# A change to a kernel

A Trainium2 kernel in raw Bass. Each change is traced through the code before it is run; then its result is given, and at the end why.

## The inputs

From the reference program:

~~~python
kernel_name = 'mk_vit_tower_d1_tok_img768_r4_cbe535'
~~~

The reference program's inputs, by name, type and shape:

~~~text
x: float32 [64, 3, 224, 224]
L0_tok_decode_weights: float32 [196, 192, 256]
L0_tok_decode_biases: float32 [196, 192]
L0_tok_merge_weights: float32 [196, 3]
L0_tok_merge_biases: float32 [196]
L0_attn_Wq: float32 [192, 768]
L0_attn_Wk: float32 [192, 768]
L0_attn_Wv: float32 [192, 384]
L0_attn_Wg: float32 [192, 384]
L0_attn_Wo: float32 [384, 192]
L0_attn_gn_weight: float32 [384]
L0_attn_gn_bias: float32 [384]
L0_ffn_switch_w: float32 [192, 8]
L0_ffn_switch_b: float32 [8]
L0_ffn_w1: float32 [8, 192, 768]
L0_ffn_b1: float32 [8, 768]
L0_ffn_w2: float32 [8, 768, 192]
L0_ffn_b2: float32 [8, 192]
~~~

## The kernel

This version passes the check below. Parts that the changes do not touch are left out, as marked.

~~~python
from contextlib import ExitStack
import numpy as np
import concourse.bass as bass
from concourse import mybir
ALU = mybir.AluOpType
ACT = mybir.ActivationFunctionType
AX = mybir.AxisListType
F32 = mybir.dt.float32
I32 = mybir.dt.int32
U32 = mybir.dt.uint32
BF16 = mybir.dt.bfloat16
B = 64
C = 3
N = 196
PD = 256
D = 192
H = 6
DQK = 128
DV = 64
E = 8
F = 768
HALF = N // 2
KC = PD // 128
DC = 96
ND = D // DC
NP = H // 2
NT = 2 * B
PAIRS = B // 2
TOKENS = B * N
CAP = int(1.25 * TOKENS / E)
EPS = 1e-5
RING = 7
# ... lines 33 to 38 stand in the diff
SLOTS = 4
NG += -NG % SLOTS
ROW = D + 4
EMPTY = 16384.0
PSTEPS = 28
ISTEPS = 14
TRIES = 2 * SLOTS - 1
PROUNDS = PSTEPS // TRIES
EARLY = PROUNDS + ISTEPS // TRIES
ROUNDS_OF_GROUPS = NG // SLOTS
FIXES = -(-EARLY * SLOTS // (ROUNDS_OF_GROUPS - EARLY))
assert FIXES <= SLOTS and FIXES * (ROUNDS_OF_GROUPS - EARLY) == EARLY * SLOTS
def constants():
    f = np.float32
    pos = np.arange(N, dtype=f)
    half = DQK // 2
    inv = (f(1.0) / f(10000.0) ** (np.arange(half, dtype=f) / f(half))).astype(f)
    angle = pos[:, None] * inv[None, :]
    zeta = (np.arange(half, dtype=f) + f(half)) / f(DQK)
    cos_t = np.zeros((128, 2, N), f)
    sin_t = np.zeros((128, 2, N), f)
    for k, sign in enumerate((1.0, -1.0)):
        decay = zeta[None, :] ** (f(sign) * pos[:, None] / f(512.0))
        c = (np.cos(angle) * decay).T.astype(f)
        s = (np.sin(angle) * decay).T.astype(f)
        cos_t[:, k] = np.concatenate([c, c])
        sin_t[:, k] = np.concatenate([-s, s])
    gam = np.array([1.0 - 2.0 ** (-(5 + h)) for h in range(H)], dtype=f)
    diff = pos[:, None] - pos[None, :]
    dm = gam[:, None, None] ** np.maximum(diff, 0)[None] * (diff >= 0).astype(f)[None]
    row = np.maximum(dm.sum(-1, keepdims=True), 1e-6)
    dm = (dm / np.sqrt(row) * DQK ** -0.5).astype(f)
    dmt = dm.transpose(2, 0, 1)
    mask = np.concatenate([dmt[:HALF], dmt[HALF:, :, HALF:]], axis=2)
    blk = np.zeros((128, 128), f)
    blk[:64, :64] = blk[64:, 64:] = 1.0 / 64
    steps = np.zeros((PSTEPS + ISTEPS,), f)
    steps[:PSTEPS] = 0.5 ** np.arange(1, PSTEPS + 1)
    steps[PSTEPS:] = 2.0 ** np.arange(ISTEPS - 1, -1, -1)
    tid = (np.arange(NT)[None, :] * HALF + np.arange(HALF)[:, None]).astype(f)
    NK = -(-TOKENS // G)
    fill = np.zeros((128, 2 * ROW), f)
    fill[:, ROW - 1] = fill[:, 2 * ROW - 1] = EMPTY
    regs = (np.arange(E) * REGION).astype(f)
    return {
        "c_cos": cos_t.reshape(128, -1), "c_sin": sin_t.reshape(128, -1),
        "c_mask": np.ascontiguousarray(mask).reshape(HALF, -1),
        "c_block": blk, "c_ident": np.eye(128, dtype=f),
        "c_before": np.triu(np.ones((HALF, HALF), f), 1),
        "c_steps": np.broadcast_to(steps, (HALF, PSTEPS + ISTEPS)).copy(),
        "c_tid": tid,
        "c_region": np.broadcast_to(regs, (HALF, E)).copy(),
        "c_expert": np.broadcast_to(np.tile(np.arange(E, dtype=f), 4), (HALF, 4 * E)).copy(),
        "c_fill": fill,
        "c_sizes": np.broadcast_to(np.arange(NK, dtype=f) * G, (E, NK)).reshape(1, -1).copy(),
        "c_upto": np.tril(np.ones((E, E), f)).reshape(1, -1),
        "c_group": np.arange(NG, dtype=f).reshape(1, -1),
    }
class Chain:
    def __init__(self, eng, sem):
        self.eng, self.sem, self.n, self.off = eng, sem, 0, None
    def now(self):
        return self.n if self.off is None else self.off + self.n
# ... lines 102 to 108 left out
    def link(self, ins, alone=None):
        self.n += 1
        ins.then_inc(self.sem, 1)
        wait = self.eng.wait_ge(self.sem, self.now())
        if alone is not None:
            wait.then_inc(alone, 1)
def later(r):
    return not isinstance(r, int) or r > 0
# ... lines 117 to 125 left out
def tokenize(nc, a, h_dram, bias_dram, xT):
    with ExitStack() as ctx:
        def sb(name, shape, dt=F32):
            return ctx.enter_context(nc.sbuf_tensor("tok_" + name, shape, dt))
        def sem(name):
            return ctx.enter_context(nc.semaphore(name))
# ... lines 132 to 145 left out
        ident = sb("ident", [128, 128])
# ... lines 147 to 151 left out
        banks = [ctx.enter_context(nc.psum_tensor(f"tok{i}", [128, 512], F32)) for i in range(8)]
# ... lines 153 to 157 left out
        h_out = [sem(f"tok_h_out{s}") for s in range(RING)]
# ... lines 159 to 165 left out
        block = ctx.enter_context(nc.Block())
        @block.sync
        def _(sp):
# ... lines 169 to 172 left out
            def load(j, s):
                sp.dma_start(patches[:, s], a["patches"][bass.ds(j, 1)].rearrange("o p x -> (o p) x")).then_inc(pair_in[s], 16)
            def load_bias(j, s):
                sp.dma_start(brow[:, s], bias_dram[bass.ds(j, 1)]).then_inc(brow_in[s], 16)
            def store(j, s):
                sp.dma_start(h_dram[bass.ds(j, 1)].rearrange("o u b f -> (o u b) f"), hs[:, s]).then_inc(h_out[s], 16)
            load(0, 0)
            sp.dma_start(ident[:], a["c_ident"]).then_inc(const_in, 16)
# ... lines 181 to 197 left out
            for s in range(RING):
                sp.wait_ge(h_out[s], 16 * ROUNDS)
# ... lines 200 to 204 left out
        def _(act):
            act.wait_ge(const_in, 32)
            act.wait_ge(setup, 2)
            def scale_first_channel(r, s):
                act.wait_ge(pair_in[s], r * 16 + 16)
                for u in range(2):
                    ins = act.activation(mix[:, s, u], pix[:, s, u, 0], ACT.Copy,
                                         scale=mwb[:, bass.ds(r * (RING * 2 * C) + (s * 2 + u) * C, 1)])
                ins.then_inc(scaled, 1)
            def copy_h(r, s):
                act.wait_ge(multiplied, r * RING + (s + 1))
                if later(r):
                    act.wait_ge(h_out[s], r * 16)
# ... lines 218 to 221 left out
            def copy_xt(r, s):
                act.wait_ge(turned, r * RING + (s + 1))
                for c in range(ND):
                    src = banks[TB[s]][0:DC, c * 128:(c + 1) * 128].rearrange("p (u b) -> p u b", u=2)
                    dst = xT.rearrange("p b c (u i) -> p c u b i", u=2)[:, c, :, :, bass.ds(r * RING + s, 1)]
                    ins = act.activation(dst.rearrange("p u b o -> p u (b o)"), src, ACT.Copy)
                ins.then_inc(xt_copied, 1)
            def step(r, s):
                scale_first_channel(r, s)
                if later(r) or s >= 1:
                    copy_h(*before(r, s, 1))
                if later(r) or s >= 2:
                    root(*before(r, s, 2))
                if later(r) or s >= 4:
# ... lines 236 to 248 left out
        def _(dve):
# ... lines 250 to 258 left out
            def merge_channels(r, s):
                dve.wait_ge(scaled, r * RING + (s + 1))
                for c in range(1, C):
                    for u in range(2):
                        ins = dve.scalar_tensor_tensor(
                            out=mix[:, s, u], in0=pix[:, s, u, c],
                            scalar=mwb[:, bass.ds(r * (RING * 2 * C) + (s * 2 + u) * C + c, 1)],
# ... lines 266 to 280 left out
            def step(r, s):
                merge_channels(r, s)
                if later(r) or s >= 1:
                    count(*before(r, s, 1))
                if later(r) or s >= 2:
# ... lines 286 to 297 left out
        def _(pe):
            pe.wait_ge(const_in, 32)
            pe.wait_ge(setup, 2)
            def product(r, s):
                pe.wait_ge(mixed, r * RING + (s + 1))
                if later(r) or s >= back(HB, s):
# ... lines 304 to 312 left out
            def turn(r, s):
                pe.wait_ge(normed, r * RING + (s + 1))
                if later(r) or s >= back(TB, s):
                    pe.wait_ge(xt_copied, r * RING + (s + 1 - back(TB, s)))
                for c in range(ND):
                    ins = pe.transpose(banks[TB[s]][0:DC, c * 128:(c + 1) * 128], xn[:, s, c * DC:(c + 1) * DC], ident[:])
                ins.then_inc(turned, 1)
            def step(r, s):
                product(r, s)
                if later(r) or s >= 3:
# ... lines 323 to 331 left out
class Plan:
    def __init__(self, ctx, nc, a):
        def sb(name, shape, dt=F32):
            return ctx.enter_context(nc.sbuf_tensor("plan_" + name, shape, dt))
# ... lines 336 to 353 left out
def plan_groups(dve, chain, plan, over, below, past, count, groups):
# ... lines 355 to 367 left out
    chain.link(dve.tensor_scalar(valid[:], g_e[:], float(E), float(G), ALU.is_lt, ALU.mult))
# ... lines 369 to 373 left out
def attend(nc, a, h_dram, z_dram, xT, prob, count, groups):
    with ExitStack() as ctx:
        def sb(name, shape, dt=F32):
            return ctx.enter_context(nc.sbuf_tensor("att_" + name, shape, dt))
        def sem(name):
            return ctx.enter_context(nc.semaphore(name))
        wq = sb("wq", [DC, ND, H * DQK])
        wk = sb("wk", [DC, ND, H * DQK])
        wv = sb("wv", [DC, ND, H * DV])
        wg = sb("wg", [DC, ND, H * DV])
# ... lines 384 to 386 left out
        sw = sb("sw", [DC, ND, E])
# ... lines 388 to 392 left out
        ident = sb("ident2", [128, 128])
        earlier = sb("earlier", [HALF, HALF])
        ones = sb("ones2", [HALF, HALF])
        tid = sb("tid", [HALF, NT])
        plan = Plan(ctx, nc, a)
        expert = sb("expert", [HALF, 4, E])
        x = sb("x", [DC, 2, ND, N])
# ... lines 400 to 417 left out
        xf = sb("xf", [HALF, 4, D])
        xfT = sb("xfT", [DC, 2, ND, N])
# ... lines 420 to 428 left out
        qk_bank = [ctx.enter_context(nc.psum_tensor(f"qk{i}", [128, 512], F32)) for i in range(3)]
        s_bank = [ctx.enter_context(nc.psum_tensor(f"s{i}", [128, 512], F32)) for i in range(2)]
        o_bank = ctx.enter_context(nc.psum_tensor("o_bank", [128, 512], F32))
        ma = ctx.enter_context(nc.psum_tensor("ma", [128, 512], F32))
        mb = ctx.enter_context(nc.psum_tensor("mb", [128, 512], F32))
        v_weights_in, qk_weights_in, weights_in = sem("v_weights_in"), sem("qk_weights_in"), sem("weights_in")
# ... lines 435 to 446 left out
        xf_ready, xf_turned, xfT_copied = sem("xf_ready"), sem("xf_turned"), sem("xfT_copied")
# ... lines 448 to 452 left out
        block = ctx.enter_context(nc.Block())
        qk_loads = [(wq, "Wq"), (wk, "Wk"), (cos_t, "c_cos"), (sin_t, "c_sin")]
        loads = [(wg, "Wg"), (wo, "Wo"), (gnw, "gn_w"), (gnb, "gn_b"),
                 (sw, "sw"), (swb, "sb"), (mask, "c_mask"),
                 (block64, "c_block"), (ident, "c_ident"), (earlier, "c_before"), (tid, "c_tid"),
# ... lines 458 to 461 left out
        def mark_empty(queue, experts_of_queue):
            queue.wait_ge(plan_in, 16 * len(plan.loads))
            queue.wait_ge(ends_ready, 1)
            for e in experts_of_queue:
                end = queue.value_load(plan.ends[0:1, e:e + 1], min_val=0, max_val=ZROWS - G)
                queue.dma_start(z_dram[bass.ds(end, G)].rearrange("(t p) f -> p t f", t=2), plan.fill[:]).then_inc(filled, 16)
        @block.sync
        def _(sp):
            def load_x(b, i):
                sp.dma_start(x[:, i], xT[:, bass.ds(b, 1)].rearrange("p o c n -> p (o c) n")).then_inc(x_in[i], 16)
            def load_residual(p):
                for i in range(2):
                    sp.dma_start(hres[:, i * 2:i * 2 + 2],
                                 h_dram[:, :, bass.ds(p * 2 + i, 1)].rearrange("q t i f -> q t (i f)")).then_inc(res_in, 16)
# ... lines 476 to 478 left out
            for k, (t, name) in enumerate(qk_loads + loads):
                dst = t[:] if len(t.shape) == 2 else t[:].rearrange("p x y -> p (x y)")
                src = a[name] if len(a[name].shape) == 2 else a[name].rearrange("p x y -> p (x y)")
                sp.dma_start(dst, src).then_inc(qk_weights_in if k < len(qk_loads) else weights_in, 16)
# ... lines 483 to 501 left out
        def _(pe):
            pe.wait_ge(v_weights_in, 16)
            def product(out, lhs, rhs):
                for c in range(ND):
                    ins = pe.matmul(out, lhs(c), rhs(c), start=(c == 0), stop=(c == ND - 1))
# ... lines 507 to 522 left out
            def project(p, i, n):
                b = p * 2 + i
                if later(b) or n >= 3:
# ... lines 526 to 532 left out
            def scores(p, i, hp):
                b = p * 2 + i
                pe.wait_ge(qk_rotated, b * 6 + (2 * hp + 2))
                for j in range(2):
                    h = 2 * hp + j
                    if later(b) or h >= 2:
# ... lines 539 to 543 left out
            def outputs(p, i, hp):
                b = p * 2 + i
                pe.wait_ge(s_decayed, b * 6 + (2 * hp + 2))
                if later(b) or hp >= 1:
                    pe.wait_ge(o_copied, b * 3 + hp)
                for j in range(2):
                    h = 2 * hp + j
                    at = slice(j * DV, (j + 1) * DV)
                    pe.matmul(o_bank[at, 0:N], v[:, i, 0, h * DV:(h + 1) * DV], sm[:, h, 0:N], start=True, stop=False)
                    ins = pe.matmul(o_bank[at, HALF:N], v[:, i, 1, h * DV:(h + 1) * DV], sm[:, h, N:N + HALF],
# ... lines 554 to 569 left out
            def turn(tail, i, *free):
# ... lines 571 to 573 left out
                for c in range(ND):
                    for t in range(2):
                        ins = pe.transpose(bank[0:DC, c * N + t * HALF:c * N + (t + 1) * HALF],
                                           xf[:, i * 2 + t, c * DC:(c + 1) * DC], ident[0:HALF, 0:HALF])
                ins.then_inc(xf_turned, 1)
            def logits(tail):
                pe.wait_ge(xfT_copied, tail * 2 + 2)
                for t in range(4):
                    for c in range(ND):
                        ins = pe.matmul(ma[0:HALF, t * E:(t + 1) * E],
                                        xfT[:, t // 2, c, t % 2 * HALF:(t % 2 + 1) * HALF], sw[:, c],
                                        start=(c == 0), stop=(c == ND - 1))
# ... lines 586 to 593 left out
            def finish(p, i, hp, what):
                if i == 1:
                    what(p, 0, hp)
                elif later(p):
                    what(p - 1, 1, hp)
            def first_image(p, par):
                b = p * 2
                tail, routing = later(p), later(p) and later(p - 1)
# ... lines 602 to 608 left out
                if not tail:
                    pe.wait_ge(weights_in, ALL_IN)
# ... lines 611 to 634 left out
            def second_image(p, par):
                b = p * 2 + 1
                tail, routing = later(p), later(p) and later(p - 1)
# ... lines 638 to 680 left out
        def _(act):
            def copy_outputs(p, par, i, hp):
                act.wait_ge(o_made, (p * 2 + i) * 3 + (hp + 1))
                if i == 0 and hp == 0 and later(p) and later(p - 1):
                    act.wait_ge(wo_made, (p - 1) * 2)
                act.activation(cc[:, par, i, hp], o_bank[:, 0:N], ACT.Copy).then_inc(o_copied, 1)
            def copy_xfT(tail, i):
                act.wait_ge(xf_turned, tail * 2 + (i + 1))
                act.activation(xfT[:, i].rearrange("p c n -> p (c n)"), (mb, ma)[i][0:DC, 0:ND * N],
                               ACT.Copy).then_inc(xfT_copied, 1)
# ... lines 691 to 693 left out
            def swap(b, n):
                act.wait_ge(qk_made, b * 6 + (n + 1))
                if later(b) or n >= 3:
# ... lines 697 to 705 left out
            def half_tanh(p, par, i, part):
                act.wait_ge(g_made, (p * 2 + i) * 2 + (part + 1))
                if later(p) and later(p - 1):
# ... lines 709 to 718 left out
            def finish(p, par, i, hp):
                if i == 1:
                    copy_outputs(p, par, 0, hp)
                elif later(p):
                    copy_outputs(p - 1, 1 - par, 1, hp)
            def image(p, par, i):
                b = p * 2 + i
                routing = i == 0 and later(p) and later(p - 1)
# ... lines 727 to 736 left out
                if i == 1 and later(p):
# ... lines 738 to 769 left out
        def _(pool):
            def rotate(b, n):
# ... lines 772 to 775 left out
                if later(b):
                    pool.wait_ge(s_made, b * 6 - (4 - n // 2 * 2))
                pool.tensor_tensor(rot[:, n], straight[:, n % 3], swapped[:, n % 3], ALU.add).then_inc(qk_rotated, 1)
            def dispatch(tail):
                pool.wait_ge(slots_ready, tail + 1).then_inc(alone, 1)
                for t in range(4):
                    pool.indirect_dma_start(z_dram, bass.IndirectOffsetOnAxis(ap=slot_i[:, t:t + 1], axis=0),
                                            row[:, t], None).then_inc(rows_out, 16)
            def pair(p):
                for n in range(2 * NP):
                    rotate(p * 2, n)
                if later(p) and later(p - 1):
# ... lines 788 to 799 left out
        def _(dve):
# ... lines 801 to 834 left out
            def straighten(p, i, n):
                b = p * 2 + i
                dve.wait_ge(qk_swapped, b * 6 + (n + 1))
                if later(b) or n >= 3:
# ... lines 839 to 841 left out
            def decay(p, i, hp):
                b = p * 2 + i
                for j in range(2):
                    h = 2 * hp + j
                    dve.wait_ge(s_made, b * 6 + (h + 1))
                    if later(b):
# ... lines 848 to 861 left out
            def add_residual(tail, i):
                if i == 0:
                    dve.wait_ge(res_in, tail * 32 + 32)
                    if later(tail):
                        dve.wait_ge(rows_out, tail * 64)
                dve.wait_ge(wo_made, tail * 2 + (i + 1))
                at = slice(i * 2, i * 2 + 2)
                dve.tensor_tensor(row[:, at, 0:D], (ma, mb)[i][0:HALF, 0:2 * D].rearrange("p (t f) -> p t f", t=2),
                                  hres[:, at], ALU.add).then_inc(res_added, 1)
# ... lines 871 to 878 left out
            def second_layernorm(tail):
# ... lines 880 to 883 left out
                for t in range(4):
                    ins = dve.tensor_scalar(xf[:, t], row[:, t, 0:D], lmv[:, t, 0:1], ly[:, t:t + 1],
# ... lines 886 to 894 left out
            def route_tokens(tail):
# ... lines 896 to 906 left out
                dve.tensor_tensor(prob.rearrange("p e t -> p t e")[:, bass.ds(tail * 4, 4), :], chosen[:, 0:4],
                                  row[:, :, D + 2:D + 3].broadcast_to(wide), ALU.mult)
                chain.link(dve.tensor_copy(row[:, :, D + 3], tid[:, bass.ds(tail * 4, 4)]))
# ... lines 910 to 918 left out
            def first_image(p, par):
                tail, routing = later(p), later(p) and later(p - 1)
# ... lines 921 to 924 left out
                else:
                    dve.wait_ge(weights_in, ALL_IN)
# ... lines 927 to 946 left out
            def second_image(p, par):
                tail = later(p)
                straighten(p, 1, 0)
                straighten(p, 1, 1)
                decay(p, 0, 2)
                gates(p, par, 1)
                if tail:
                    gate_outputs(p - 1, 1 - par)
                straighten(p, 1, 2)
                straighten(p, 1, 3)
                output_statistics(p, par, 0)
                if tail:
                    add_residual(p - 1, 0)
                decay(p, 1, 0)
                straighten(p, 1, 4)
                if tail:
                    add_residual(p - 1, 1)
                straighten(p, 1, 5)
                decay(p, 1, 1)
                if tail:
                    row_statistics(p - 1)
                    second_layernorm(p - 1)
            def pair(p, par):
                first_image(p, par)
                second_image(p, par)
            pair(0, 0)
            pair(1, 1)
            with dve.Fori(1, PAIRS // 2) as r:
                chain.enter(r - 1, PER_ROUND)
                for par in range(2):
                    pair(r * 2 + par, par)
            chain.leave(PAIRS // 2 - 1)
            decay(PAIRS - 1, 1, 2)
            shift_logits(PAIRS - 2)
            route_tokens(PAIRS - 2)
            output_statistics(PAIRS - 1, 1, 1)
            prepare_statistics()
            read_group_statistics(PAIRS - 1)
            scale_groupnorm(PAIRS - 1)
            place_tokens(PAIRS - 2)
            gate_outputs(PAIRS - 1, 1)
            for i in range(2):
                add_residual(PAIRS - 1, i)
            row_statistics(PAIRS - 1)
            second_layernorm(PAIRS - 1)
            shift_logits(PAIRS - 1)
            route_tokens(PAIRS - 1)
            place_tokens(PAIRS - 1)
            dve.memset(plan.ends[:, E:E + 1], E * REGION)
            dve.tensor_copy(plan.ends[:, 0:E], count[0:1]).then_inc(ends_ready, 1)
            dve.wait_ge(plan_in, 16 * len(plan.loads))
            scratch = [straight[0:1, i].rearrange("p j n -> p (j n)") for i in range(2)]
            scratch.append(swapped[0:1].rearrange("p i j n -> p (i j n)"))
            plan_groups(dve, chain, plan,
                        scratch[0][:, 0:E * plan.NK].rearrange("p (e k) -> p e k", e=E),
                        scratch[1][:, 0:E * E].rearrange("p (e k) -> p e k", e=E),
                        scratch[2][:, 0:NG * E].rearrange("p (g e) -> p g e", e=E), count, groups)
PER_ROUND = 96
def experts(nc, a, z_dram, limits_dram, prob, groups, out):
    with ExitStack() as ctx:
        def sb(name, shape, dt=F32):
            return ctx.enter_context(nc.sbuf_tensor("ffn_" + name, shape, dt))
        def sem(name):
# ... lines 1010 to 1023 stand in the diff
        y = sb("y", [128, S, T, D])
        token = sb("token", [128, S, T], U32)
        above = sb("above", [128, S, T])
        same = sb("same", [128, S, T])
        mine = sb("mine", [128, S, T])
        rest = sb("rest", [128, S, T])
        ident = sb("ident", [128, 128])
        fix_rows = sb("fix_rows", [128, FIXES, T, ROW])
        fix_lim = sb("fix_lim", [128, FIXES, 2])
        fix_kept = sb("fix_kept", [128, FIXES, T])
        fix_same = sb("fix_same", [128, FIXES, T])
        fix_xf = sb("fix_xf", [128, FIXES, T, D])
        fix_y = sb("fix_y", [128, FIXES, T, D])
        fix_token = sb("fix_token", [128, FIXES, T], U32)
        steps = sb("steps", [HALF, PSTEPS + ISTEPS])
        tid = sb("tid", [HALF, NT])
        ones = sb("ones", [HALF, HALF], BF16)
        hit = sb("hit", [HALF, E, NT], BF16)
        twos = sb("twos", [HALF, E, NT // 2], BF16)
        fours = sb("fours", [HALF, E, NT // 4], BF16)
        unlike = sb("unlike", [HALF, E, NT])
        late = sb("late", [HALF, E, NT])
        hits = sb("hits", [HALF, E])
        limit = sb("limit", [HALF, E, 2])
        trial = sb("trial", [HALF, E])
# ... lines 1049 to 1056 stand in the diff
        rows_in = [sem(f"ffn_rows_in{s}") for s in range(S)]
        weights_in = [sem(f"ffn_weights_in{s}") for s in range(S)]
        xf_made, xf_turned, xfT_copied = sem("ffn_xf_made"), sem("ffn_xf_turned"), sem("ffn_xfT_copied")
        h_made, h_active, o_made = sem("ffn_h_made"), sem("ffn_h_active"), sem("ffn_o_made")
        o_read, y_made = sem("ffn_o_read"), sem("ffn_y_made")
        y_out = [sem(f"ffn_y_out{s}") for s in range(S)]
        chain_sem, alone = sem("ffn_chain"), sem("ffn_alone")
        block = ctx.enter_context(nc.Block())
        lim_in = [sem(f"lim_in{s}") for s in range(S)]
        fix_in = [sem(f"fix_in{j}") for j in range(FIXES)]
        fix_out = [sem(f"fix_out{j}") for j in range(FIXES)]
        fix_made, tables_in, ones_made = sem("fix_made"), sem("search_tables_in"), sem("search_ones")
# ... lines 1069 to 1074 stand in the diff
        def _(sp):
            def load(g, s):
# ... lines 1077 to 1083 stand in the diff
            def load_limit(g, s):
                e = sp.value_load(groups[0:1, bass.ds(g, 1), 0], min_val=0, max_val=E - 1)
                sp.dma_start(lim[:, s], limits_dram[bass.ds(e, 1)].broadcast_to([128, 2])).then_inc(lim_in[s], 16)
            def load_fix(f, j):
                e = sp.value_load(groups[0:1, bass.ds(f, 1), 0], min_val=0, max_val=E - 1)
                r = sp.value_load(groups[0:1, bass.ds(f, 1), 1], min_val=0, max_val=ZROWS - G)
                sp.dma_start(fix_rows[:, j], z_dram[bass.ds(r, G)].rearrange("(t p) f -> p t f", p=128)).then_inc(fix_in[j], 16)
                sp.dma_start(fix_lim[:, j], limits_dram[bass.ds(e, 1)].broadcast_to([128, 2])).then_inc(fix_in[j], 16)
            def free_slot(i, s):
                sp.wait_ge(y_made, i * S + (s + 1 - S))
            load(0, 0)
            sp.dma_start(ident[:], a["c_ident"]).then_inc(ident_in, 16)
            sp.dma_start(steps[:], a["c_steps"]).then_inc(tables_in, 16)
            sp.dma_start(tid[:], a["c_tid"]).then_inc(tables_in, 16)
            for s in range(1, S):
                load(s, s)
            with sp.Fori(1, EARLY) as i:
                for s in range(S):
                    free_slot(i, s)
                    load(i * S + s, s)
            for s in range(S - 1):
                free_slot(EARLY, s)
                load(EARLY * S + s, s)
            sp.wait_ge(limits_ready, EARLY - PROUNDS)
            sp.dma_start(limits_dram.rearrange("e x -> (e x)").unsqueeze(0),
                         limit[0:1].rearrange("p e x -> p (e x)")).then_inc(limits_out, 16)
            sp.wait_ge(limits_out, 16)
            for s in range(S):
                load_limit(EARLY * S + s, s)
            free_slot(EARLY, S - 1)
            load(EARLY * S + S - 1, S - 1)
            for j in range(FIXES):
                load_fix(j, j)
            with sp.Fori(EARLY + 1, ROUNDS_OF_GROUPS) as i:
                for s in range(S):
                    free_slot(i, s)
                    load(i * S + s, s)
                    load_limit(i * S + s, s)
                    if s < FIXES:
                        sp.wait_ge(fix_made, i * FIXES + (s + 1 - (EARLY + 1) * FIXES))
                        load_fix(i * FIXES + (s - EARLY * FIXES), s)
        @block.vector
        def _(dve):
            chain = Chain(dve, chain_sem)
            wide = [HALF, E, NT]
            def normalize(i, s):
                dve.wait_ge(rows_in[s], i * 16 + 16)
                for t in range(T):
                    ins = dve.tensor_scalar(xf[:, s, t], rows[:, s, t, 0:D], rows[:, s, t, D:D + 1],
                                            rows[:, s, t, D + 1:D + 2], ALU.subtract, ALU.mult)
                ins.then_inc(xf_made, 1)
            def number_tokens(i, s):
                if later(i):
                    dve.wait_ge(y_out[s], i * (T * 16))
                return dve.tensor_copy(token[:, s], rows[:, s, :, D + 3])
            def weigh(i, s):
                p, number = rows[:, s, :, D + 2], rows[:, s, :, D + 3]
                dve.wait_ge(lim_in[s], i * 16 - (EARLY - 1) * 16)
                dve.tensor_scalar(above[:, s], p, lim[:, s, 0:1], None, ALU.is_gt)
                chain.link(dve.tensor_scalar(same[:, s], p, lim[:, s, 0:1], None, ALU.is_equal))
                chain.link(dve.scalar_tensor_tensor(out=same[:, s], in0=number, scalar=lim[:, s, 1:2], in1=same[:, s],
                                                    op0=ALU.is_le, op1=ALU.mult))
                chain.link(dve.tensor_tensor(above[:, s], above[:, s], same[:, s], ALU.add))
                chain.link(dve.tensor_tensor(mine[:, s], p, above[:, s], ALU.mult))
                chain.link(dve.tensor_tensor(rest[:, s], p, mine[:, s], ALU.subtract))
                for t in range(T):
                    ins = dve.scalar_tensor_tensor(out=base[:, s, t], in0=xf[:, s, t], scalar=rest[:, s, t:t + 1],
                                                   in1=rows[:, s, t, 0:D], op0=ALU.mult, op1=ALU.add)
                chain.link(ins)
            def combine(i, s, weight, rest):
                dve.wait_ge(o_made, group_of(i, s) + 1)
                src = o_bank[s % 2][:, 0:T * D].rearrange("p (t f) -> p t f", t=T)
                dve.tensor_tensor(made[:, s], src, b2[:, s].unsqueeze(1).broadcast_to([128, T, D]),
                                  ALU.add).then_inc(o_read, 1)
                dve.wait_ge(o_read, group_of(i, s) + 1)
                for t in range(T):
                    ins = dve.scalar_tensor_tensor(out=y[:, s, t], in0=made[:, s, t], scalar=weight(t),
                                                   in1=rest(t), op0=ALU.mult, op1=ALU.add)
# ... lines 1162 to 1171 left out
            def try_limit(k, phase):
                step = steps[:, bass.ds(k, 1)]
# ... lines 1174 to 1176 left out
            def sum_hits(n):
                dve.wait_ge(summed, n + 1)
                chain.link(dve.tensor_reduce(hits[:], total[0:HALF, 0:E * SPAN].rearrange("p (e k) -> p e k", e=E),
                                             AX.X, ALU.add))
            def judge(k, phase):
# ... lines 1182 to 1186 left out
                chain.link(dve.scalar_tensor_tensor(out=limit[:, :, phase], in0=good[:], scalar=steps[:, bass.ds(k, 1)],
# ... lines 1188 to 1200 left out
                combine(i, s, lambda t: rows[:, s, t, D + 2:D + 3], lambda t: rows[:, s, t, 0:D])
            def settle_ties():
                fold_hits(dve.tensor_tensor(hit[:], prob, limit[:, :, 0:1].broadcast_to(wide), ALU.is_gt))
                sum_hits(PSTEPS)
                chain.link(dve.tensor_scalar(short[:], hits[:], -1.0, float(CAP), ALU.mult, ALU.add))
                chain.link(dve.tensor_tensor(unlike[:], prob, limit[:, :, 0:1].broadcast_to(wide), ALU.not_equal))
                chain.link(dve.scalar_tensor_tensor(out=late[:], in0=unlike[:], scalar=2 * EMPTY,
                                                    in1=tid[:].unsqueeze(1).broadcast_to(wide), op0=ALU.mult, op1=ALU.add))
            def fix(i, j):
                dve.wait_ge(fix_in[j], i * 32 - (EARLY - 1) * 32)
                p, number = fix_rows[:, j, :, D + 2], fix_rows[:, j, :, D + 3]
                if not isinstance(i, int) or i > EARLY:
                    dve.wait_ge(fix_out[j], i * (T * 16) - EARLY * T * 16)
                for t in range(T):
                    dve.tensor_scalar(fix_xf[:, j, t], fix_rows[:, j, t, 0:D], fix_rows[:, j, t, D:D + 1],
                                      fix_rows[:, j, t, D + 1:D + 2], ALU.subtract, ALU.mult)
                dve.tensor_scalar(fix_kept[:, j], p, fix_lim[:, j, 0:1], None, ALU.is_gt)
                chain.link(dve.tensor_scalar(fix_same[:, j], p, fix_lim[:, j, 0:1], None, ALU.is_equal))
                chain.link(dve.scalar_tensor_tensor(out=fix_same[:, j], in0=number, scalar=fix_lim[:, j, 1:2],
                                                    in1=fix_same[:, j], op0=ALU.is_le, op1=ALU.mult))
                for t in range(T):
                    dve.scalar_tensor_tensor(out=fix_y[:, j, t], in0=fix_xf[:, j, t], scalar=fix_rows[:, j, t, D + 2:D + 3],
                                             in1=fix_rows[:, j, t, 0:D], op0=ALU.mult, op1=ALU.add)
                chain.link(dve.tensor_tensor(fix_kept[:, j], fix_kept[:, j], fix_same[:, j], ALU.add))
                chain.link(dve.scalar_tensor_tensor(out=fix_kept[:, j], in0=fix_kept[:, j], scalar=EMPTY, in1=number,
                                                    op0=ALU.mult, op1=ALU.add))
                dve.tensor_copy(fix_token[:, j], fix_kept[:, j]).then_inc(fix_made, 1)
            def late_group(i, s):
                number_tokens(i, s)
                normalize_next(i, s)
                weigh(i, s)
                if s < FIXES:
                    fix(i, s)
                combine(i, s, lambda t: mine[:, s, t:t + 1], lambda t: base[:, s, t])
            dve.memset(ones[:], 1.0).then_inc(ones_made, 1)
            chain.link(dve.memset(limit[:], 0.0))
            dve.wait_ge(tables_in, 32)
            normalize(0, 0)
            for s in range(S):
                early_group(0, s, 0)
            with dve.Fori(1, PROUNDS) as i:
                chain.enter(i - 1, 6 * TRIES)
                for s in range(S):
                    early_group(i, s, 0)
            chain.leave(PROUNDS - 1)
            settle_ties()
            with dve.Fori(PROUNDS, EARLY) as i:
                chain.enter(i - PROUNDS, 6 * TRIES)
                for s in range(S):
                    early_group(i, s, 1)
            chain.leave(EARLY - PROUNDS)
            for s in range(S):
                late_group(EARLY, s)
            with dve.Fori(EARLY + 1, LAST) as i:
                chain.enter(i - EARLY - 1, 6 * S + 4 * FIXES)
                for s in range(S):
                    late_group(i, s)
            chain.leave(LAST - EARLY - 1)
            for s in range(S):
                late_group(LAST, s)
        @block.tensor
        def _(pe):
            pe.wait_ge(ident_in, 16)
            def turn(i, s):
# ... lines 1265 to 1284 stand in the diff
                if later(i) or s >= 2:
                    pe.wait_ge(o_read, group_of(i, s) - 1)
                for t in range(T):
                    for m in range(FM):
                        if t == 0:
                            pe.wait_ge(h_active, i * (S * FM) + (s * FM + m + 1))
                        ins = pe.matmul(o_bank[s % 2][:, t * D:(t + 1) * D], hid[:, s, m, t * 128:(t + 1) * 128],
                                        w2[:, s, m], start=(m == 0), stop=(m == FM - 1))
                ins.then_inc(o_made, 1)
            def count_hits(n):
                pe.wait_ge(counted, n + 1)
                spans = NT // 4 // SPAN
                for k in range(spans):
                    ins = pe.matmul(total[0:HALF, 0:E * SPAN], ones[:], fours[:, :, k * SPAN:(k + 1) * SPAN],
                                    start=(k == 0), stop=(k == spans - 1))
                ins.then_inc(summed, 1)
            def turn_next(i, s):
                if s + 1 < S:
                    turn(i, s + 1)
                elif not (isinstance(i, int) and i == LAST):
                    turn(i + 1, 0)
            def early_group(i, s, phase):
                up(i, s)
                turn_next(i, s)
                count_hits(i * TRIES + (2 * s + phase))
                down(i, s)
                if s + 1 < S:
                    count_hits(i * TRIES + (2 * s + 1 + phase))
            def late_group(i, s):
                up(i, s)
                turn_next(i, s)
                down(i, s)
            turn(0, 0)
            pe.wait_ge(ones_made, 1)
            for s in range(S):
                early_group(0, s, 0)
            with pe.Fori(1, PROUNDS) as i:
                for s in range(S):
                    early_group(i, s, 0)
            count_hits(PSTEPS)
            with pe.Fori(PROUNDS, EARLY) as i:
                for s in range(S):
                    early_group(i, s, 1)
            with pe.Fori(EARLY, LAST) as i:
                for s in range(S):
                    late_group(i, s)
            for s in range(S):
                late_group(LAST, s)
        @block.scalar
# ... lines 1334 to 1346 stand in the diff
                if s + 1 < S:
                    copy_x(i, s + 1)
                elif not isinstance(i, int) or i + 1 < NG // S:
                    copy_x(i + 1, 0)
            copy_x(0, 0)
            for s in range(S):
                group(0, s)
            with act.Fori(1, NG // S - 1) as i:
                for s in range(S):
                    group(i, s)
            for s in range(S):
                group(NG // S - 1, s)
        @block.gpsimd
        def _(pool):
            def scatter(i, s):
                pool.wait_ge(y_made, group_of(i, s) + 1).then_inc(alone, 1)
                for t in range(T):
                    pool.indirect_dma_start(out, bass.IndirectOffsetOnAxis(ap=token[:, s, t:t + 1], axis=0),
                                            y[:, s, t], None, bounds_check=TOKENS - 1,
                                            oob_is_err=False).then_inc(y_out[s], 16)
            def scatter_fix(i, j):
                pool.wait_ge(fix_made, i * FIXES + (j + 1 - EARLY * FIXES)).then_inc(alone, 1)
                for t in range(T):
                    pool.indirect_dma_start(out, bass.IndirectOffsetOnAxis(ap=fix_token[:, j, t:t + 1], axis=0),
                                            fix_y[:, j, t], None, bounds_check=TOKENS - 1,
                                            oob_is_err=False).then_inc(fix_out[j], 16)
            with pool.Fori(0, EARLY) as i:
                for s in range(S):
                    scatter(i, s)
            for s in range(S):
                pool.wait_ge(y_out[s], 16 * T * EARLY)
            with pool.Fori(EARLY, ROUNDS_OF_GROUPS) as i:
                for s in range(S):
                    if s < FIXES:
                        scatter_fix(i, s)
                    scatter(i, s)
            for s in range(S):
                pool.wait_ge(y_out[s], 16 * T * ROUNDS_OF_GROUPS)
            for j in range(FIXES):
                pool.wait_ge(fix_out[j], 16 * T * (ROUNDS_OF_GROUPS - EARLY))
def laid_out(inputs):
    x = np.asarray(inputs["x"])
    c = np.ascontiguousarray
    x = x.reshape(B, C, 14, 16, 14, 16).transpose(2, 4, 3, 5, 1, 0).reshape(2, HALF, KC, 128, C, B)
    w = np.asarray(inputs["L0_tok_decode_weights"]).reshape(2, HALF, D, KC, 128)
    mw = np.asarray(inputs["L0_tok_merge_weights"]).reshape(2, HALF, C).transpose(1, 0, 2)
    out = {
        "patches": np.concatenate([x.transpose(1, 3, 0, 4, 2, 5).reshape(HALF, 128, -1),
                                   w.transpose(1, 4, 0, 3, 2).reshape(HALF, 128, -1)], axis=2),
        "mw_b": np.broadcast_to(mw.reshape(1, -1), (128, HALF * 2 * C)).copy(),
        "mw_rows": c(mw),
        "dec_bias": c(np.asarray(inputs["L0_tok_decode_biases"]).reshape(2, HALF, D).transpose(1, 0, 2)),
        "merge_bias": c(np.asarray(inputs["L0_tok_merge_biases"]).reshape(2, HALF).T),
    }
    for n in ("Wq", "Wk", "Wv", "Wg"):
        out[n] = c(np.asarray(inputs["L0_attn_" + n]).reshape(ND, DC, -1).transpose(1, 0, 2))
    out["Wo"] = c(np.asarray(inputs["L0_attn_Wo"]).reshape(NP, 128, D).transpose(1, 0, 2))
    out["gn_w"] = c(np.asarray(inputs["L0_attn_gn_weight"]).reshape(NP, 128).T)
# ... lines 1405 to 1411 stand in the diff
    out.update(constants())
    return out
def build(nc, a, out):
    h_dram = nc.dram_tensor("h_rows", (HALF, 2, B, D), F32, kind="Internal").ap()
    bias_dram = nc.dram_tensor("bias_rows", (HALF, 2, D), F32, kind="Internal").ap()
    z_dram = nc.dram_tensor("dispatched", (ZROWS, ROW), F32, kind="Internal").ap()
    limits_dram = nc.dram_tensor("limits", (E, 2), F32, kind="Internal").ap()
    with ExitStack() as ctx:
        prob = ctx.enter_context(nc.sbuf_tensor("prob", [HALF, E, NT], F32))
        count = ctx.enter_context(nc.sbuf_tensor("count", [HALF, E], F32))
        groups = ctx.enter_context(nc.sbuf_tensor("groups", [1, NG, 2], I32))
        with nc.sbuf_tensor("xT", [DC, B, ND, N], F32) as xT:
            tokenize(nc, a, h_dram, bias_dram, xT[:])
            attend(nc, a, h_dram, z_dram, xT[:], prob[:], count, groups)
        experts(nc, a, z_dram, limits_dram, prob[:], groups, out.rearrange("b n f -> (b n) f"))
def kernel(**inputs):
    import concourse.bacc as bacc
    from concourse.bass_utils import run_bass_kernel_spmd
    nc = bacc.Bacc("TRN2", target_bir_lowering=False, num_devices=1)
    arrays, a = {}, {}
    for name, value in laid_out(inputs).items():
        arrays["in_" + name] = value
        a[name] = nc.dram_tensor("in_" + name, value.shape, F32, kind="ExternalInput").ap()
    out = nc.dram_tensor("out", (B, N, D), F32, kind="ExternalOutput").ap()
    build(nc, a, out)
    r = run_bass_kernel_spmd(nc, [arrays], core_ids=[0])
    return r.results[0]["out"]
~~~

## The check

Each version is built for the chip and then run in the instruction-level simulator with its race detector on. The run must end, and the outputs must be finite and agree with the reference within bounds. A version can fail by a data race, a semaphore race, a deadlock, NaN or inf, wrong values, a read of memory that it has not written, or a refusal by the build. The simulator fills memory that was never written with NaN and refuses most reads of bytes that still belong to an earlier tile.

## Change 1, to the kernel above

~~~diff
--- before.py
+++ after.py
@@ -33,6 +33,7 @@
 ROUNDS = HALF // RING
 G = 256
 FM = F // 128
+LOW = D - 128
 REGION = TOKENS + G
 ZROWS = E * REGION + G
 NG = (TOKENS + E * (G - 1)) // G
@@ -1010,14 +1011,14 @@
             return ctx.enter_context(nc.semaphore(name))
         T = G // 128
         S = SLOTS
-        w1 = sb("w1", [DC, S, ND, F])
+        w1 = sb("w1", [128, S, F + F // 2])
         w2 = sb("w2", [128, S, FM, D])
         b1 = sb("b1", [128, S, FM])
         b2 = sb("b2", [128, S, D])
         lim = sb("lim", [128, S, 2])
         rows = sb("rows", [128, S, T, ROW])
         xf = sb("xf", [128, S, T, D])
-        xfT = sb("xfT", [DC, S, ND, G])
+        xfT = sb("xfT", [128, S, 2, G])
         hid = sb("hid", [128, S, FM, G])
         base = sb("base", [128, S, T, D])
         made = sb("made", [128, S, T, D])
@@ -1049,8 +1050,8 @@
         good = sb("good", [HALF, E])
         short = sb("short", [HALF, E])
         SPAN = 16
-        total = ctx.enter_context(nc.psum_tensor("total", [128, 512], F32))
-        h_bank = [ctx.enter_context(nc.psum_tensor(f"ffn_h{i}", [128, 512], F32)) for i in range(3)]
+        h_bank = [ctx.enter_context(nc.psum_tensor(f"ffn_h{i}", [128, 512], F32)) for i in range(4)]
+        total = h_bank[2][:, G:]
         o_bank = [ctx.enter_context(nc.psum_tensor(f"ffn_o{i}", [128, 512], F32)) for i in range(2)]
         x_bank = [ctx.enter_context(nc.psum_tensor(f"ffn_x{i}", [128, 512], F32)) for i in range(2)]
         ident_in = sem("ident_in")
@@ -1069,6 +1070,8 @@
         counted, summed, limits_ready, limits_out = sem("counted"), sem("summed"), sem("limits_ready"), sem("limits_out")
         WEIGHTS_IN = 4 * 16
         LAST = ROUNDS_OF_GROUPS - 1
+        def h_out(m):
+            return h_bank[m // 4 * 2 + m % 2][:, m // 2 % 2 * G:(m // 2 % 2 + 1) * G]
         def group_of(i, s):
             return i * S + s
         @block.sync
@@ -1077,7 +1080,7 @@
                 e = sp.value_load(groups[0:1, bass.ds(g, 1), 0], min_val=0, max_val=E - 1)
                 r = sp.value_load(groups[0:1, bass.ds(g, 1), 1], min_val=0, max_val=ZROWS - G)
                 sp.dma_start(rows[:, s], z_dram[bass.ds(r, G)].rearrange("(t p) f -> p t f", p=128)).then_inc(rows_in[s], 16)
-                sp.dma_start(w1[:, s], a["w1"][bass.ds(e, 1)].rearrange("o p c f -> (o p) c f")).then_inc(weights_in[s], 16)
+                sp.dma_start(w1[:, s], a["w1"][bass.ds(e, 1)].rearrange("o p f -> (o p) f")).then_inc(weights_in[s], 16)
                 sp.dma_start(w2[:, s], a["w2"][bass.ds(e, 1)].rearrange("o p m f -> (o p) m f")).then_inc(weights_in[s], 16)
                 sp.dma_start(b1[:, s], a["b1"][bass.ds(e, 1)].rearrange("o p m -> (o p) m")).then_inc(weights_in[s], 16)
                 sp.dma_start(b2[:, s], a["b2"][bass.ds(e, 1)].rearrange("o p f -> (o p) f")).then_inc(weights_in[s], 16)
@@ -1265,20 +1268,23 @@
                 pe.wait_ge(xf_made, group_of(i, s) + 1)
                 if later(i) or s >= 2:
                     pe.wait_ge(xfT_copied, group_of(i, s) - 1)
-                for c in range(ND):
-                    for t in range(T):
-                        ins = pe.transpose(x_bank[s % 2][0:DC, c * G + t * 128:c * G + (t + 1) * 128],
-                                           xf[:, s, t, c * DC:(c + 1) * DC], ident[:])
+                for t in range(T):
+                    for c in range(2):
+                        ins = pe.transpose(x_bank[s % 2][:, c * G + t * 128:c * G + (t + 1) * 128],
+                                           xf[:, s, t, c * LOW:c * LOW + 128], ident[:])
                 ins.then_inc(xf_turned, 1)
             def up(i, s):
                 pe.wait_ge(weights_in[s], i * WEIGHTS_IN + WEIGHTS_IN)
                 pe.wait_ge(xfT_copied, group_of(i, s) + 1)
                 for m in range(FM):
-                    if (later(i) or s) and m % 2 == 0:
-                        pe.wait_ge(h_active, i * (S * FM) + (s - 1) * FM + (m + 2))
-                    for c in range(ND):
-                        ins = pe.matmul(h_bank[m // 2][:, m % 2 * G:(m % 2 + 1) * G], w1[:, s, c, m * 128:(m + 1) * 128],
-                                        xfT[:, s, c], start=(c == 0), stop=(c == ND - 1))
+                    if (later(i) or s) and m not in (2, 3):
+                        pe.wait_ge(h_active, i * (S * FM) + (s - 1) * FM + (m + 3 if m < 2 else m + 1))
+                    pe.matmul(h_out(m), w1[:, s, m * 128:(m + 1) * 128], xfT[:, s, 1 - m % 2], start=(m not in (2, 3)),
+                              stop=False, skip_group_check=True)
+                for m in range(FM):
+                    at = slice(m % 2 * LOW, (m % 2 + 1) * LOW)
+                    ins = pe.matmul(h_out(m), w1[at, s, F + m // 2 * 128:F + (m // 2 + 1) * 128], xfT[at, s, m % 2],
+                                    start=False, stop=True, skip_group_check=True)
                     if m % 2:
                         ins.then_inc(h_made, 1)
             def down(i, s):
@@ -1334,13 +1340,13 @@
         def _(act):
             def copy_x(i, s):
                 act.wait_ge(xf_turned, group_of(i, s) + 1)
-                act.activation(xfT[:, s].rearrange("p c g -> p (c g)"), x_bank[s % 2][0:DC, 0:ND * G],
+                act.activation(xfT[:, s].rearrange("p c g -> p (c g)"), x_bank[s % 2][:, 0:2 * G],
                                ACT.Copy).then_inc(xfT_copied, 1)
             def gelu(i, s):
                 for m in range(FM):
                     if m % 2 == 0:
                         act.wait_ge(h_made, i * (S * FM // 2) + s * (FM // 2) + (m // 2 + 1))
-                    act.activation(hid[:, s, m], h_bank[m // 2][:, m % 2 * G:(m % 2 + 1) * G], ACT.Gelu,
+                    act.activation(hid[:, s, m], h_out(m), ACT.Gelu,
                                    bias=b1[:, s, m:m + 1]).then_inc(h_active, 1)
             def group(i, s):
                 gelu(i, s)
@@ -1405,7 +1411,10 @@
     out["gn_b"] = c(np.asarray(inputs["L0_attn_gn_bias"]).reshape(NP, 128).T)
     out["sw"] = c(np.asarray(inputs["L0_ffn_switch_w"]).reshape(ND, DC, E).transpose(1, 0, 2))
     out["sb"] = np.broadcast_to(np.tile(np.asarray(inputs["L0_ffn_switch_b"]), 4), (HALF, 4 * E)).copy()
-    out["w1"] = c(np.asarray(inputs["L0_ffn_w1"]).reshape(E, ND, DC, F).transpose(0, 2, 1, 3))
+    w1 = np.asarray(inputs["L0_ffn_w1"]).reshape(E, D, FM, 128)
+    full = [w1[:, :128, m] if m % 2 else w1[:, LOW:, m] for m in range(FM)]
+    rest = [np.concatenate([w1[:, :LOW, m], w1[:, 128:, m + 1]], axis=1) for m in range(0, FM, 2)]
+    out["w1"] = np.concatenate(full + rest, axis=2)
     out["w2"] = c(np.asarray(inputs["L0_ffn_w2"]).reshape(E, FM, 128, D).transpose(0, 2, 1, 3))
     out["b1"] = c(np.asarray(inputs["L0_ffn_b1"]).reshape(E, FM, 128).transpose(0, 2, 1))
     out["b2"] = np.broadcast_to(np.asarray(inputs["L0_ffn_b2"])[:, None, :], (E, 128, D)).copy()
~~~

### Trace

1. The hunks in order.
 - Constants: `LOW = D - 128` = 64.
 - SBUF: `w1` becomes [128, 4, 1152] and `xfT` becomes [128, 4, 2, 256].
 - PSUM: `h_bank` grows from 3 to 4 tensors. `total` is no longer a bank of its own but `h_bank[2][:, G:]`.
 - New helper `h_out(m)` maps m to a bank and a half.
 - `load`: the `w1` DMA takes a 2-D source.
 - PE `turn`: transposes of 128 columns starting at 0 and 64.
 - PE `up`: one pass with K=128, then one with K=64, new `h_active` waits, `skip_group_check=True`.
 - ACT: `copy_x` reads 128 partitions; `gelu` reads `h_out(m)`.
 - Host: `w1` is repacked.

2. Space. PSUM holds 4 + 2 + 2 = 8 banks of [128, 512] fp32, exactly the eight. `w1` per partition goes from 4·2·768·4 = 24576 bytes to 4·1152·4 = 18432; `xfT` keeps 4·2·256·4 bytes. SBUF does not grow. `total` is now an access pattern with 256 columns; its users take 0:E·SPAN = 0:128, inside it.

3. Host layout. With FM = 6, `full` gives six [E, 128, 128] blocks, 768 columns: even m holds features 64..191, odd m holds 0..127. `rest` gives three blocks, 384 columns: rows 0..63 are features 0..63 of the even m, rows 64..127 are features 128..191 of m+1. The total of 1152 matches the tile and the DMA `"o p f -> (o p) f"`. Four weight DMAs remain, so `WEIGHTS_IN = 64` still holds.

4. Does each product pair the right features? `turn` puts features 0..127 into c=0 and 64..191 into c=1, at columns c·256 + t·128, the last ending at 512. `copy_x` copies all 128 partitions. In pass one even m uses `xfT[:, s, 1]` (64..191) and odd m uses `xfT[:, s, 0]` (0..127). In pass two even m uses partitions 0..63 of c=0, features 0..63; odd m uses partitions 64..127 of c=1, features 128..191. Both operands start on the same partition, 0 or 64. The sums cover all 192 features once.

5. `h_out` by hand: m=0 is bank 0 columns 0..255; m=1 bank 1 low; m=2 bank 0 high; m=3 bank 1 high; m=4 bank 2 low; m=5 bank 3 low. `total` occupies bank 2 columns 256..383.

6. Do the accumulation flags work with two groups in a bank? m=0 has start=True, which clears the bits of all of bank 0; m=2 has start=False and finds them clear, so it overwrites. m=3 does the same after m=1. m=4 and m=5 start their own banks. Pass two has start=False everywhere and adds. This is the first idiom in the Trainium skill's page on PSUM: first_mm only on the first matmul in the bank, disjoint columns. For bank 2, `count_hits` runs on PE after `up` or after `down`, never inside `up`, so neither start falls into the other's open sum; clearing bits leaves data. Values close.

7. Row tiles: pass two uses row tile 0 for m=0, 2, 4 (banks 0, 0, 2) and row tile 64 for m=1, 3, 5 (banks 1, 1, 3). No bank is written from two of the half-height row tiles. That closes the pair of tensor writes.

8. Reuse waits for s=1 of round 0, where the threshold is m+3 or m+1: m=0 waits for 3 (gelu 0..2 of s=0), m=1 for 4, m=4 for 5, m=5 for 6. m=2 and m=3 follow the waits of m=0 and m=1. Every half is read before it is overwritten. In a middle trip, i=5 s=0, the base is 120 − 6 = 114 and m=0 waits for 117, the third gelu of group 19. Closed for the bytes; no cyclic wait appears, since gelu needs only `h_made` of a group already issued.

9. `h_made` still rises three times per group: after m=1, m=3, m=5 of pass two. `gelu` for m=0 waits for `s*3 + 1`. At that point m=0 and m=1 are finished. Are the two banks quiet then? PE has still to issue pass-two m=2, which writes bank 0 columns 256..511, and m=3, which writes bank 1 high. No PE wait stands between m=1 and m=2 in the second loop.

10. So after `h_made` reaches 1 in group 0, ACT reads `h_bank[0][:, 0:256]` for gelu 0 while PE writes `h_bank[0][:, 256:512]` for m=2. Nothing orders these two. Gelu 1 on bank 1 against m=3 is the same shape. The bytes are disjoint, but bank and quadrants (all four) are equal. The same PSUM page says a tensor write and a ScalarE read in one bank × quadrant collide, at disjoint columns too, and that guarding must go by bank. Before the change the three banks held pairs (0,1), (2,3), (4,5), so `h_made` freed a whole bank before ACT touched it; the new mapping splits each pair over two banks.

11. Is the overlap likely in time? m=2 follows m=1 directly on PE, whereas ACT needs only the semaphore. The accesses meet, or are at least unordered, in every group from the first.

12. Bank 2 has a second case. `early_group` does `up`, `turn_next`, `count_hits`. `count_hits` waits on `counted`, and no `h_active` wait covers gelu 4 of the current group, so PE may write `total` while ACT reads `h_out(4)`. Further, `sum_hits` on DVE reads `total` after `summed`, while the next `up` may write m=4 into bank 2, or ACT may read it there. The printed waits of `up` (weights, `xfT_copied`, `h_active`) do not name the DVE read. The DVE body of `early_group` is left out, so an indirect order cannot be fully excluded there; step 10 does not depend on it.

13. Operand legality: fp32 matmul into fp32 PSUM, N = 256 within one bank; transposes [128,128] fp32 with `ident`; ACT reads PSUM at whole 4-byte addresses. `xfT` and `w1` are fully written before use through `xfT_copied` and `weights_in`. Nothing unwritten is read. Whether the group check accepts two sums in one bank is set aside by `skip_group_check=True`.

14. Weighing. Indexing, packing, written bits and byte-level waits all hold, so values alone would be right. The fault met first is in group 0: ACT reading bank 0 for m=0 against PE writing bank 0 for m=2, unordered, then bank 1 likewise, then bank 2 through `total`. If the detector judges PSUM by bank, this stops the run as a conflict; if it judges only by bytes, the version runs through. The forecast is a PSUM bank conflict, with the byte-level reading as the remaining chance of passing.

Verdict before the run: it fails with a data race (chance of passing: 35 in 100).

### Result

The version failed with a data race.

~~~text
PsumBankConflict: PSUM bank conflict (core 0): Activation READ(ffn_h0) and the earlier PE WRITE(ffn_h0) both use PSUM bank 0, partitions 0-31, and nothing orders them: the earlier instruction is PE instruction #5597 and engine Activation is only synchronized with PE instructions through #5596.
Prior Instruction I-7287 :  PE Matmult out=[dt.float32@ffn_h0_set+256:[[512, 128], [1, 256]]] in=[dt.float32@ffn_xfT_set:[[2048, 64], [1, 256]], dt.float32@ffn_w1_set+896:[[4608, 64], [1, 128]]] start_tensor_calc=False stop_tensor_calc=True tile_size=(64, 128) tile_position=(0, 0) 
Current Instruction I-8488 : ACT Activation wait:S[ffn_h_made]>=1 out=[dt.float32@ffn_hid_set:[[6144, 128], [1, 256]]] in=[dt.float32@ffn_h0_set:[[512, 128], [1, 256]], dt.float32@ffn_b1_set:[[24, 128], [1, 1]], 1, 0] func=ActivationFunctionType.Gelu  update:S[ffn_h_active]++1
~~~

## Trying a fix

Step 10: PE #5597, I-7287, is the m=2 write (`ffn_h0` +256, `w1` +896); ACT I-8488 waits `h_made`>=1, covering only #5596. A repair that keeps the packing must order whole banks: bank pairs before `gelu`, and step 12's `total` sharing against ACT and DVE.

~~~diff
--- before.py
+++ after.py
@@ -1069,4 +1069,5 @@
         fix_made, tables_in, ones_made = sem("fix_made"), sem("search_tables_in"), sem("search_ones")
         counted, summed, limits_ready, limits_out = sem("counted"), sem("summed"), sem("limits_ready"), sem("limits_out")
+        hits_read = sem("hits_read")
         WEIGHTS_IN = 4 * 16
         LAST = ROUNDS_OF_GROUPS - 1
@@ -1181,5 +1182,5 @@
                 dve.wait_ge(summed, n + 1)
                 chain.link(dve.tensor_reduce(hits[:], total[0:HALF, 0:E * SPAN].rearrange("p (e k) -> p e k", e=E),
-                                             AX.X, ALU.add))
+                                             AX.X, ALU.add), hits_read)
             def judge(k, phase):
                 sum_hits(k + phase)
@@ -1311,6 +1312,9 @@
                     turn(i + 1, 0)
             def early_group(i, s, phase):
+                if later(i) or s:
+                    pe.wait_ge(hits_read, i * TRIES + (2 * s + phase))
                 up(i, s)
                 turn_next(i, s)
+                pe.wait_ge(h_active, i * (S * FM) + (s * FM + FM - 1))
                 count_hits(i * TRIES + (2 * s + phase))
                 down(i, s)
@@ -1332,4 +1336,5 @@
                 for s in range(S):
                     early_group(i, s, 1)
+            pe.wait_ge(hits_read, EARLY * TRIES + 1)
             with pe.Fori(EARLY, LAST) as i:
                 for s in range(S):
@@ -1345,6 +1350,6 @@
             def gelu(i, s):
                 for m in range(FM):
-                    if m % 2 == 0:
-                        act.wait_ge(h_made, i * (S * FM // 2) + s * (FM // 2) + (m // 2 + 1))
+                    if m % 4 == 0:
+                        act.wait_ge(h_made, i * (S * FM // 2) + s * (FM // 2) + (m // 4 + 2))
                     act.activation(hid[:, s, m], h_out(m), ACT.Gelu,
                                    bias=b1[:, s, m:m + 1]).then_inc(h_active, 1)
~~~

`gelu` starts on banks 0 and 1 after m=3, on 2 and 3 after m=5. `count_hits` follows gelu 4, and each `up` follows every earlier read of `total`: 7 per round, then 43 in all. The risk is the left-out DVE code: `judge` likely calls `sum_hits` once per try, before anything that needs the next `up`. Otherwise the new count could deadlock. A pass is likelier than not. Chance of passing: 83 in 100.

The patched version passed the check.

The pass bears out the new order and ends without a deadlock, so `hits_read` reaches 43; no hunk was tested alone, and the patched version was not run on a chip. That `judge` calls `sum_hits` is printed in the patch's context lines; that this comes once per try, before anything that needs the next `up`, rested on left-out lines. The patch orders the accesses that share a bank and keeps the packing. It makes Gelu 0 wait for m=3 too, though only m=2 shares its bank, and holds all of `up` for `hits_read`, where a wait before m=4 would do.

## Why change 1 failed

Accesses to PSUM by different engines must be ordered by bank and quadrant, not by address: the Trainium skill's PSUM page says that a TensorE write and a ScalarE read there collide even at disjoint columns, and that a colliding reader mostly gets wrong data. Before the change an increment of `h_made` came with its bank finished. After it, the increment after m=1 releases Gelu 0 on bank 0 while m=2 may still be writing the upper half of that bank. If the two overlapped on a chip, the run would normally report an error and the Gelu's input would probably be wrong.

The trace in hindsight. The forecast was right, at a chance of passing of 35 in 100. Steps 9 and 10 decided it. Step 14's doubt, whether the detector judges by bank or by bytes, is settled by the message: by bank and partitions. Step 12's sharing of bank 2 by `total` and m=4 rests partly on the left-out DVE body of `early_group` and was not run to a message; the patched version orders it with `h_active` and `hits_read`. Step 10's bank 1 case, gelu 1 against m=3, was not run by itself either.

To carry over. When matmul outputs are remapped over PSUM banks, check for each completion increment that no later PE write to the same bank and quadrants, in whatever columns, is unordered with the ACT or DVE access that the increment releases.
